# Split-precision projections in the gated cross-attention kernel: operand dtype and set of partial products

A Trainium2 kernel in raw Bass, reviewed for correctness before it was run.

## The reference

~~~python
import numpy as np
import jax
import jax.numpy as jnp
def _softmax(x, axis=-1):
    return jax.nn.softmax(x, axis=axis)
def _gelu(x):
    return jax.nn.gelu(x, approximate=True)
def _silu(x):
    return jax.nn.silu(x)
def _sigmoid(x):
    return jax.nn.sigmoid(x)
def _layernorm(x, axis=-1, eps=1e-05):
    m = jnp.mean(x, axis=axis, keepdims=True)
    v = jnp.var(x, axis=axis, keepdims=True)
    return (x - m) / jnp.sqrt(v + eps)
def _scatter_add(tgt, idx, src, axis=0):
    return tgt.at[idx].add(src)
def _segment_sum(src, seg, n):
    return jax.ops.segment_sum(src, seg, n)
kernel_name = 'mk_flamingo_gated_d1_seqx_r2_d109e3'
def setup_inputs(seed: int=0):
    np.random.seed(seed)
    _w = jnp.asarray
    def _rec_inputs():
        import jax
        import jax.numpy as jnp
        _rk = jax.random.key(seed)
        x = -0.000125 + 0.9999 * jax.random.normal(jax.random.fold_in(_rk, 1), (8, 512, 2048), jnp.float32)
        _lenS = 512 - jax.random.randint(jax.random.fold_in(_rk, 7), (8,), 0, max(1, 512 // 4) + 1, jnp.int32)
        _lenS2 = 512 - jax.random.randint(jax.random.fold_in(_rk, 8), (8,), 0, max(1, 512 // 4) + 1, jnp.int32)
        _ctx_4096P = jax.random.normal(jax.random.fold_in(_rk, 11), (8, 16, 2048), jnp.float32)
        _ctx_4096c = jax.random.dirichlet(jax.random.fold_in(_rk, 511), 0.3 * jnp.ones((16,), jnp.float32), (8, 512))
        _ctx_4096t = jnp.einsum('bsk,bkd->bsd', _ctx_4096c, _ctx_4096P)
        _ctx_4096t = _ctx_4096t * jax.lax.rsqrt(jnp.mean(jnp.square(_ctx_4096t)) + 1e-12) * 0.953939
        ctx_4096 = -1.52775e-05 + 0.999936 * (_ctx_4096t + 0.3 * jax.random.normal(jax.random.fold_in(_rk, 611), (8, 512, 2048), jnp.float32))
        _validS = jnp.arange(512)[None, :] < _lenS[:, None]
        _validS2 = jnp.arange(512)[None, :] < _lenS2[:, None]
        _causal = jnp.tril(jnp.ones((512, 512), dtype=bool))
        mask_Bx1x4096_ff1 = jnp.where(jnp.ones((8, 1, 2048), dtype=bool), 1.0, 0.0).astype(jnp.float32)
        _g = jax.random.normal(jax.random.fold_in(_rk, 9001), (2, 1), jnp.float32)
        _g = jnp.sign(_g) * jnp.maximum(jnp.abs(_g), 1.0) + (_g == 0) * 1.0
        g_xattn = _g[0]
        g_ffn = _g[1]
        return (x, ctx_4096, mask_Bx1x4096_ff1, g_xattn, g_ffn)
    x, ctx_4096, mask_Bx1x4096_ff1, g_xattn, g_ffn = _rec_inputs()
    def _L0_xattn_setup():
        import jax, jax.numpy as jnp
        import numpy as np
        W = 128
        H = 8
        D = 512
        DK = D // 2
        def _to_patches(x):
            b, d, s = x.shape
            np_ = s // W
            return x.reshape(b, d, np_, W).transpose(0, 2, 1, 3).reshape(b * np_, d, W)
        key = jax.random.key(seed)
        ks = jax.random.split(key, 10)
        B, S = (8, 2048)
        qk = jax.random.normal(ks[0], (B, D, S), dtype=jnp.float32)
        v = jax.random.normal(ks[1], (B, D, S), dtype=jnp.float32)
        masks = jnp.ones((B, 1, S), dtype=jnp.float32)
        sc = 1.0 / np.sqrt(D)
        Wq = jax.random.normal(ks[2], (DK, D), dtype=jnp.float32) * sc
        bq = jnp.zeros((DK,), dtype=jnp.float32)
        Wk = jax.random.normal(ks[3], (DK, D), dtype=jnp.float32) * sc
        bk = jnp.zeros((DK,), dtype=jnp.float32)
        Wv = jax.random.normal(ks[4], (DK, D), dtype=jnp.float32) * sc
        bv = jnp.zeros((DK,), dtype=jnp.float32)
        Wo = jax.random.normal(ks[5], (D, DK), dtype=jnp.float32) * (1.0 / np.sqrt(DK))
        bo = jnp.zeros((D,), dtype=jnp.float32)
        return dict(qk=qk, v=v, masks=masks, Wq=Wq, bq=bq, Wk=Wk, bk=bk, Wv=Wv, bv=bv, Wo=Wo, bo=bo)
    _L0_xattn_all = _L0_xattn_setup()
    _L0_xattn_in = {k: v for k, v in _L0_xattn_all.items() if k in ('Wq', 'bq', 'Wk', 'bk', 'Wv', 'bv', 'Wo', 'bo')}
    del _L0_xattn_all
    def _L0_ffn_setup():
        import jax, jax.numpy as jnp
        import numpy as np
        N_STREAMS = 4
        DIM = 512
        SINKHORN_ITERS = 50
        SINKHORN_TAU = 0.1
        RMS_EPS = 1.1920929e-07
        def sinkhorn_log(logits, num_iters=SINKHORN_ITERS, tau=SINKHORN_TAU):
            Z = logits / tau
            u0 = jnp.zeros(Z.shape[:-1], Z.dtype)
            v0 = jnp.zeros_like(u0)
            def step(carry, _):
                u, v = carry
                u = -jax.nn.logsumexp(Z + v[..., None, :], axis=-1)
                v = -jax.nn.logsumexp(Z + u[..., :, None], axis=-2)
                return ((u, v), None)
            (u, v), _ = jax.lax.scan(step, (u0, v0), None, length=num_iters)
            return jnp.exp(Z + u[..., :, None] + v[..., None, :])
        key = jax.random.key(seed)
        ks = jax.random.split(key, 6)
        B, T = (4, 1024)
        n, C = (N_STREAMS, DIM)
        wd = n * C
        x = jax.random.normal(ks[0], (B, T, wd), dtype=jnp.float32)
        W_res = 0.01 * jax.random.normal(ks[1], (n * n, wd), dtype=jnp.float32)
        W_pre = 0.01 * jax.random.normal(ks[2], (n, wd), dtype=jnp.float32)
        W_post = 0.01 * jax.random.normal(ks[3], (n, wd), dtype=jnp.float32)
        H_res_base = jnp.full((n, n), -0.5, dtype=jnp.float32)
        H_res_base = H_res_base.at[jnp.arange(n), jnp.arange(n)].set(0.0)
        H_pre_base = jnp.zeros((n,), dtype=jnp.float32).at[0].set(1.0)
        H_post_base = jnp.zeros((n,), dtype=jnp.float32)
        gate = jnp.array([5.0], dtype=jnp.float32)
        W_branch = 1.0 / np.sqrt(C) * jax.random.normal(ks[4], (C, C), dtype=jnp.float32)
        return {'x': x, 'W_res': W_res, 'W_pre': W_pre, 'W_post': W_post, 'H_res_base': H_res_base, 'H_pre_base': H_pre_base, 'H_post_base': H_post_base, 'gate': gate, 'W_branch': W_branch}
    _L0_ffn_all = _L0_ffn_setup()
    _L0_ffn_in = {k: v for k, v in _L0_ffn_all.items() if k in ('W_res', 'W_pre', 'W_post', 'H_res_base', 'H_pre_base', 'H_post_base', 'gate', 'W_branch')}
    del _L0_ffn_all
    return {'x': x, 'ctx_4096': ctx_4096, 'mask_Bx1x4096_ff1': mask_Bx1x4096_ff1, 'g_xattn': g_xattn, 'g_ffn': g_ffn, 'L0_xattn_Wq': _L0_xattn_in['Wq'], 'L0_xattn_bq': _L0_xattn_in['bq'], 'L0_xattn_Wk': _L0_xattn_in['Wk'], 'L0_xattn_bk': _L0_xattn_in['bk'], 'L0_xattn_Wv': _L0_xattn_in['Wv'], 'L0_xattn_bv': _L0_xattn_in['bv'], 'L0_xattn_Wo': _L0_xattn_in['Wo'], 'L0_xattn_bo': _L0_xattn_in['bo'], 'L0_ffn_W_res': _L0_ffn_in['W_res'], 'L0_ffn_W_pre': _L0_ffn_in['W_pre'], 'L0_ffn_W_post': _L0_ffn_in['W_post'], 'L0_ffn_H_res_base': _L0_ffn_in['H_res_base'], 'L0_ffn_H_pre_base': _L0_ffn_in['H_pre_base'], 'L0_ffn_H_post_base': _L0_ffn_in['H_post_base'], 'L0_ffn_gate': _L0_ffn_in['gate'], 'L0_ffn_W_branch': _L0_ffn_in['W_branch']}
def reference(x, ctx_4096, mask_Bx1x4096_ff1, g_xattn, g_ffn, L0_xattn_Wq, L0_xattn_bq, L0_xattn_Wk, L0_xattn_bk, L0_xattn_Wv, L0_xattn_bv, L0_xattn_Wo, L0_xattn_bo, L0_ffn_W_res, L0_ffn_W_pre, L0_ffn_W_post, L0_ffn_H_res_base, L0_ffn_H_pre_base, L0_ffn_H_post_base, L0_ffn_gate, L0_ffn_W_branch):
    import jax
    import jax.numpy as jnp
    def _L0_xattn_ref(qk, v, masks, Wq, bq, Wk, bk, Wv, bv, Wo, bo):
        import jax, jax.numpy as jnp
        import numpy as np
        W = 128
        H = 8
        D = 512
        DK = D // 2
        def _to_patches(x):
            b, d, s = x.shape
            np_ = s // W
            return x.reshape(b, d, np_, W).transpose(0, 2, 1, 3).reshape(b * np_, d, W)
        B, _, S = qk.shape
        np_ = S // W
        qp = _to_patches(qk)
        vp = _to_patches(v)
        mp = _to_patches(masks)
        q = jnp.einsum('ed,bdw->bew', Wq, qp) + bq[:, None]
        k = jnp.einsum('ed,bdw->bew', Wk, qp) + bk[:, None]
        val = jnp.einsum('ed,bdw->bew', Wv, vp) + bv[:, None]
        BN = q.shape[0]
        dh = DK // H
        qh = q.reshape(BN, H, dh, W)
        kh = k.reshape(BN, H, dh, W)
        vh = val.reshape(BN, H, dh, W)
        scores = jnp.einsum('bhdi,bhdj->bhij', qh, kh) / jnp.sqrt(jnp.asarray(dh, qh.dtype))
        scores = jnp.where(mp[:, :, None, :] > 0, scores, jnp.asarray(-1000000000.0, scores.dtype))
        attn = jax.nn.softmax(scores, axis=-1)
        o = jnp.einsum('bhij,bhdj->bhdi', attn, vh).reshape(BN, DK, W)
        o = jax.nn.gelu(o, approximate=False)
        out = jnp.einsum('de,bew->bdw', Wo, o) + bo[:, None]
        out = out.reshape(B, np_, D, W).transpose(0, 2, 1, 3).reshape(B, D, S)
        out = out * masks
        return out
    def _L0_ffn_ref(x, W_res, W_pre, W_post, H_res_base, H_pre_base, H_post_base, gate, W_branch):
        import jax, jax.numpy as jnp
        import numpy as np
        N_STREAMS = 4
        DIM = 512
        SINKHORN_ITERS = 50
        SINKHORN_TAU = 0.1
        RMS_EPS = 1.1920929e-07
        def sinkhorn_log(logits, num_iters=SINKHORN_ITERS, tau=SINKHORN_TAU):
            Z = logits / tau
            u0 = jnp.zeros(Z.shape[:-1], Z.dtype)
            v0 = jnp.zeros_like(u0)
            def step(carry, _):
                u, v = carry
                u = -jax.nn.logsumexp(Z + v[..., None, :], axis=-1)
                v = -jax.nn.logsumexp(Z + u[..., :, None], axis=-2)
                return ((u, v), None)
            (u, v), _ = jax.lax.scan(step, (u0, v0), None, length=num_iters)
            return jnp.exp(Z + u[..., :, None] + v[..., None, :])
        B, T, nC = x.shape
        n = N_STREAMS
        C = nC // n
        x_norm = x * jax.lax.rsqrt(jnp.mean(x * x, axis=-1, keepdims=True) + RMS_EPS)
        H_res_logits = (x_norm @ W_res.T).reshape(B, T, n, n) + H_res_base
        H_pre_logits = x_norm @ W_pre.T + H_pre_base
        H_post_logits = x_norm @ W_post.T + H_post_base
        H_res = sinkhorn_log(H_res_logits)
        H_pre = jax.nn.softmax(H_pre_logits, axis=-1)
        H_post = jax.nn.softmax(H_post_logits, axis=-1)
        g = jax.nn.sigmoid(gate)[0]
        I = jnp.eye(n, dtype=H_res.dtype)
        H_res = (1.0 - g) * I + g * H_res
        x_streams = x.reshape(B, T, n, C)
        x_pre = jnp.einsum('btnc,btn->btc', x_streams, H_pre)
        y = x_pre @ W_branch
        x_mixed = jnp.einsum('btij,btjc->btic', H_res, x_streams)
        y_distributed = jnp.einsum('btc,btn->btnc', y, H_post)
        return (x_mixed + y_distributed).reshape(B, T, nC)
    x = x + jnp.tanh(g_xattn[0]) * _L0_xattn_ref(_layernorm(x, axis=-1), ctx_4096, mask_Bx1x4096_ff1, L0_xattn_Wq, L0_xattn_bq, L0_xattn_Wk, L0_xattn_bk, L0_xattn_Wv, L0_xattn_bv, L0_xattn_Wo, L0_xattn_bo)
    x = x + jnp.tanh(g_ffn[0]) * _L0_ffn_ref(_layernorm(x, axis=-1), L0_ffn_W_res, L0_ffn_W_pre, L0_ffn_W_post, L0_ffn_H_res_base, L0_ffn_H_pre_base, L0_ffn_H_post_base, L0_ffn_gate, L0_ffn_W_branch)
    return x
_drawn_inputs = setup_inputs
def setup_inputs(seed=0):
    import zlib
    import numpy as np
    out = dict(_drawn_inputs(seed))
    spreads = {'L0_xattn_bq': (0.0, 0.8),
     'L0_xattn_bk': (0.0, 0.8),
     'L0_xattn_bv': (0.0, 0.1),
     'L0_xattn_bo': (0.0, 0.1),
     'L0_ffn_H_post_base': (0.0, 0.642)}
    factors = {}
    for name, (base, spread) in spreads.items():
        noise = np.random.default_rng([zlib.crc32(name.encode()), seed]).standard_normal(out[name].shape)
        drawn = base * np.exp(spread * noise) if base else spread * noise
        out[name] = jnp.asarray(drawn.astype(out[name].dtype))
    for name, factor in factors.items():
        out[name] = (out[name] * factor).astype(out[name].dtype)
    return out
~~~

## The kernel before

This version passed the check below.

Parts that the change does not touch are left out, as marked.

~~~python
from contextlib import ExitStack
import concourse.bass as bass
from concourse import mybir
F32 = mybir.dt.float32
BF16 = mybir.dt.bfloat16
ALU = mybir.AluOpType
ACT = mybir.ActivationFunctionType
AX = mybir.AxisListType
P = 128
B, D, S = 8, 512, 2048
W = 128
HEADS, DH = 8, 32
E = HEADS * DH
DT = D // P
ET = E // P
HPT = P // DH
CH = 4 * W
NC = S // CH
WPC = CH // W
UNITS = S // W * ET
UPC = UNITS // NC
WO_COLS = 512
NW = S // WO_COLS
SCALE = float(DH) ** -0.5
NEG = -float(2 ** 40)
LN_EPS = 1e-5
RMS_EPS = 1.1920929e-07
N = 4
C = S // N
NL = 32
ITERS = 50
TAU = 0.1
SEG = 10
FIRST_USES = [("v", 0, 0), ("v", 0, 1), ("q", 0, 0), ("q", 0, 1), ("k", 0, 0), ("k", 0, 1)]
PROJ_USES = list(FIRST_USES)
for _c in range(NC + 1):
    if _c + 1 < NC:
        PROJ_USES += [(kind, _c + 1, i) for kind in "qkv" for i in range(2)]
    if _c:
        PROJ_USES += [("o", _c - 1, t) for t in range(DT)]
USES = len(PROJ_USES)
OUTPUT_AT = 6
GELU_AT = 2
ROWS = 3 * DH
STACK_DMAS = 6 * HPT + 1
STACKED = 16 * STACK_DMAS
SC = S // P
RETURNS = range(SEG, ITERS, SEG)
SMALL = 10 + 3 * len(RETURNS)
DVE_ATT = 6
DVE_FFN = 355
def use(kind, c, i):
    return PROJ_USES.index((kind, c, i))
def uses_at(c):
    return [(kind, c + 1, i) for kind in "qkv" for i in range(2)]
def bcast(ap, axis, n):
    ap = ap.unsqueeze(axis)
    shape = list(ap.shape)
    shape[axis] = n
    return ap.broadcast_to(shape)
class Chain:
    def __init__(self, eng, sem, per_batch):
        self.eng, self.sem, self.per, self.n, self.base = eng, sem, per_batch, 0, 0
    def start(self, b):
        self.n, self.base = 0, b * self.per
    def link(self, ins):
        self.n += 1
        ins.then_inc(self.sem, 1)
        self.eng.wait_ge(self.sem, self.base + self.n)
    def end(self):
        assert self.n == self.per, (self.n, self.per)
def program(nc, x, ctx4, mask_bc, mask_t, gates, wq_t, bq, wk_t, bk, wv_t, bv, wo_t, bo, wf_t, base,
            w_branch, ident, stack_i, eye4, out):
    with ExitStack() as ctx:
        def sb(name, shape, dt=F32):
            return ctx.enter_context(nc.sbuf_tensor(name, shape, dt))
        def ps(name):
            return ctx.enter_context(nc.psum_tensor(name, [P, 512], F32))
        def sem(name):
            return ctx.enter_context(nc.semaphore(name))
        x2 = [sb("x_even", [P, DT, S]), sb("x_odd", [P, DT, S])]
        ctx_raw = sb("ctx_raw", [P, DT, CH])
        ctx_hl = sb("ctx_hl", [P, 2, DT, CH], BF16)
        x_hl = sb("x_hl", [P, 2, DT, CH], BF16)
        xn = sb("xn", [P, 2, CH])
        q_hl = sb("q_hl", [P, 2, ET, CH], BF16)
        k_hl = sb("k_hl", [P, 2, ET, CH], BF16)
        q_st = sb("q_st", [P, 2, ET, HPT, CH], BF16)
        k_st = sb("k_st", [P, 2, ET, HPT, CH], BF16)
        v_t = sb("v_t", [P, 2, WPC, E])
        probs = sb("probs", [P, 2, HPT * W])
        o_sb = sb("o_sb", [P, 2, ET, CH])
        g_sb = sb("g_sb", [P, 2, WO_COLS])
        maskbc = sb("maskbc", [P, S])
        neg_row = sb("neg_row", [1, 2, CH], BF16)
        maskt = sb("maskt", [P, S // W])
        key_bias = sb("key_bias", [P, S // W])
        wq = sb("wq", [P, 2, DT, E], BF16)
        wk = sb("wk", [P, 2, DT, E], BF16)
        wv = sb("wv", [P, 2, DT, E], BF16)
        wo = sb("wo", [P, 2, ET, D], BF16)
        w_raw = [x2[1][:, i // 2, i % 2 * (S // 2):(i % 2 + 1) * (S // 2)] for i in range(4)]
        wb = sb("wb", [P, C // P, C])
        wf = sb("wf", [P, SC, NL])
        bq_sb = sb("bq_sb", [P, ET])
        bk_sb = sb("bk_sb", [P, ET])
        bv_sb = sb("bv_sb", [P, ET])
        bo_sb = sb("bo_sb", [P, DT])
        base_sb = sb("base_sb", [P, NL])
        id_sb = sb("id_sb", [P, P])
        id_bf = sb("id_bf", [P, P], BF16)
        sti = sb("sti", [P, NL])
        eye_sb = sb("eye_sb", [P, N * N])
        eye_g = sb("eye_g", [P, N * N])
        gate_sb = sb("gate_sb", [P, 3])
        gt = sb("gt", [P, 8])
        ones = sb("ones", [P, P])
        spare = sb("spare", [P, 5])
        zero4 = sb("zero4", [P, HPT])
        csum = sb("csum", [P, NL])
        bn_a = sb("bn_a", [P, DT, 4, 6])
        mv_a = sb("mv_a", [P, DT, 2])
        ra = sb("ra", [P, 5, DT])
        negm = sb("negm", [P, 2, HPT])
        negm_hl = sb("negm_hl", [P, 2, 2, HPT], BF16)
        lnden = sb("lnden", [P, 2, P])
        rden = sb("rden", [P, 2, P])
        bn_b = sb("bn_b", [P, DT, 4, 6])
        mv_b = sb("mv_b", [P, DT, 2])
        rb = sb("rb", [P, 8, DT])
        xt_sb = sb("xt_sb", [P, 2, DT * P])
        wo_tmp = sb("wo_tmp", [P, 2, WO_COLS])
        logit = sb("logit", [P, DT, NL])
        soft = sb("soft", [P, DT, 2, N])
        smx = sb("smx", [P, DT * N])
        sln = sb("sln", [P, DT * N])
        zl = sb("zl", [P, DT, N, N])
        ke = sb("ke", [P, DT, N, N])
        kp = sb("kp", [P, DT, N, N])
        sa = sb("sa", [P, DT, N])
        sv = sb("sv", [P, DT, N])
        ssum = sb("ssum", [P, DT * N])
        cmat = sb("cmat", [P, DT, N, N])
        ccon = sb("ccon", [P, DT, N])
        pre = sb("pre", [P, DT, N])
        post = sb("post", [P, DT, N])
        xpre = xt_sb[:, 0]
        xpt = xt_sb[:, 1]
        lgs = xpt
        otile = sb("otile", [P, N, C])
        pr = [ps("pr0"), ps("pr1")]
        s_ps = ps("s_ps")
        st_ps = [ps("st0"), ps("st1")]
        av_ps = ps("av_ps")
        f0 = ps("f0")
        f1 = ps("f1")
        t_ps = [f0, s_ps]
        w_loaded = sem("w_loaded")
        x_loaded = [sem(f"x_loaded{t}") for t in range(DT)]
        ctx_loaded = sem("ctx_loaded")
        stack_loaded = [sem(f"stack_loaded{i}") for i in range(2)]
        negrow_ready = sem("negrow_ready")
        w_split = sem("w_split")
        ctx_hi = sem("ctx_hi")
# ... lines 165 to 171 left out
        gelu_hi = sem("gelu_hi")
        maskbc_loaded = sem("maskbc_loaded")
        maskt_loaded = sem("maskt_loaded")
        zeroed = sem("zeroed")
        consts_ready = sem("consts_ready")
        csum_full = sem("csum_full")
        gates_act = sem("gates_act")
        setup_done = sem("setup_done")
        var_ready = sem("var_ready")
        rs_act = sem("rs_act")
        xstat_ready = sem("xstat_ready")
        proj_full = sem("proj_full")
        qk_ready = sem("qk_ready")
        v_ready = sem("v_ready")
        wo_read = sem("wo_read")
        s_full = sem("s_full")
        max_done = sem("max_done")
        st_full = sem("st_full")
        exp_done = sem("exp_done")
        av_full = sem("av_full")
        ln_done = sem("ln_done")
        rden_done = sem("rden_done")
        o_done = sem("o_done")
        gelu_done = sem("gelu_done")
        x1_added = sem("x1_added")
        mask_ready = sem("mask_ready")
        t_full = sem("t_full")
        t_copied = sem("t_copied")
        lg_full = sem("lg_full")
        lg_copied = sem("lg_copied")
        sel_full = sem("sel_full")
        small_req = sem("small_req")
        small_done = sem("small_done")
        xp_first = sem("xp_first")
        xpre_ready = sem("xpre_ready")
        xt_full = sem("xt_full")
        xt_copied = sem("xt_copied")
        y_full = sem("y_full")
        coef_ready = sem("coef_ready")
        acc_ready = sem("acc_ready")
        out_ready = sem("out_ready")
        out_stored = [sem(f"out_stored{i}") for i in range(2)]
        dve_setup = sem("dve_setup")
        dve_att = sem("dve_att")
        dve_ffn = sem("dve_ffn")
        xr = x.rearrange("b (t p) s -> b t p s", p=P)
        cr = ctx4.rearrange("b (t p) s -> b p t s", p=P)
        outr = out.rearrange("b (t p) s -> b t p s", p=P)
        WEIGHTS = [
            *((dst.rearrange("p (t e) -> p t e", t=src.shape[0] // P), src.rearrange("(t p) e -> p t e", p=P))
              for dst, src in zip(w_raw, (wq_t, wk_t, wv_t, wo_t))),
            (wb[:], w_branch.rearrange("(t p) e -> p t e", p=P)), (wf[:], wf_t.rearrange("(t p) e -> p t e", p=P)),
            (bq_sb[:], bq), (bk_sb[:], bk), (bv_sb[:], bv), (bo_sb[:], bo), (base_sb[:], base),
            (id_sb[:], ident), (sti[:], stack_i), (eye_sb[:], eye4), (gate_sb[:], gates),
        ]
        SINK_PER_STEP = 3
        XPRE_STEPS = [16, 19, 22, 25]
        OUT_STEPS = [[k + 3, k + 4] for k in XPRE_STEPS]
        STEPS = UNITS + 2
        XSTAT_AT = 2
        T_FIRST = 8
        block = ctx.enter_context(nc.Block())
        def o_part(et, w, m):
            both = o_sb[:, w % 2, et, :].bitcast(BF16)
            return both[:, m * WO_COLS:(m + 1) * WO_COLS]
        @block.sync
        def _(sp):
            for dst, src in WEIGHTS:
                sp.dma_start(dst, src).then_inc(w_loaded, 16)
            def load_x(b, t, into):
                sp.dma_start(x2[into][:, t, :], xr[bass.ds(b, 1), t].rearrange("o p s -> (o p) s")).then_inc(x_loaded[t], 16)
            def load_ctx(b, c):
                sp.dma_start(ctx_raw[:], cr[bass.ds(b, 1), :, :, c * CH:(c + 1) * CH]
                             .rearrange("o p t s -> (o p) t s")).then_inc(ctx_loaded, 16)
            def load_masks(b):
                sp.dma_start(maskbc[:], mask_bc[bass.ds(b, 1), :].broadcast_to([P, S])).then_inc(maskbc_loaded, 16)
                sp.dma_start(maskt[:], mask_t[bass.ds(b, 1)].rearrange("o p w -> (o p) w")).then_inc(maskt_loaded, 16)
            def stack(b, c, dst, blocks):
                for r, (src, part) in enumerate(blocks):
                    for h in range(HPT):
                        sp.dma_start(dst[r * DH:(r + 1) * DH, c % 2, :, h, :],
                                     src[h * DH:(h + 1) * DH, part, :, :]).then_inc(stack_loaded[c % 2], 16)
            def body(b, turn, more, first=False):
                for c in range(NC):
                    sp.wait_ge(qk_ready, b * (4 * NC) + 4 * c + 2)
                    stack(b, c, q_st, ((q_hl, 0), (q_hl, 1), (q_hl, 0)))
                    sp.wait_ge(qk_ready, b * (4 * NC) + 4 * c + 4)
                    stack(b, c, k_st, ((k_hl, 0), (k_hl, 0), (k_hl, 1)))
                    sp.wait_ge(negrow_ready, b * NC + c + 1)
                    sp.dma_start(k_st[ROWS:ROWS + 1, c % 2].rearrange("p t h j -> p (t h) j"),
                                 bcast(neg_row[:, c % 2, :], 1, HEADS)).then_inc(stack_loaded[c % 2], 16)
                    if c < NC - 2:
                        sp.wait_ge(ctx_split, b * NC + c + 2)
                        load_ctx(b, c + 2)
                    if c == NC - 2 and more:
                        sp.wait_ge(ctx_split, b * NC + NC)
                        load_ctx(b + 1, 0)
                if more:
                    for t in range(DT):
                        if not first:
                            sp.wait_ge(out_ready, (b - 1) * (2 * DT) + 2 * (t + 1))
                        load_x(b + 1, t, 1 - turn)
                    sp.wait_ge(wo_read, (b + 1) * (DT * NW))
                    load_masks(b + 1)
                    sp.wait_ge(ctx_split, (b + 1) * NC + 1)
                    load_ctx(b + 1, 1)
            load_ctx(0, 0)
            for t in range(DT):
                load_x(0, t, 0)
            load_masks(0)
            sp.wait_ge(ctx_split, 1)
            load_ctx(0, 1)
            sp.wait_ge(setup_done, 2)
            sp.wait_ge(w_split, 5)
            body(0, 0, True, first=True)
            with sp.Fori(0, B // 2 - 1) as both:
                b = 2 * both + 1
                body(b, 1, True)
                body(b + 1, 0, True)
            body(B - 1, 1, False)
        @block.gpsimd
        def _(pool):
            pool.memset(q_st[ROWS:ROWS + 1], 1.0).then_inc(zeroed, 1)
            pool.wait_ge(zeroed, 1)
            pool.memset(spare[:, 2:3], 0.0).then_inc(zeroed, 1)
            pool.wait_ge(zeroed, 2)
            def split_ctx(b, c):
                for t in range(DT):
                    pool.wait_ge(ctx_hi, b * (NC * DT) + c * DT + t + 1)
                    ins = nc.gpsimd.tensor_tensor(ctx_hl[:, 1, t, :], ctx_raw[:, t, :], ctx_hl[:, 0, t, :],
                                                  ALU.subtract)
                ins.then_inc(ctx_split, 1)
            def split_x(b, c, t, xa, first=False):
                n = c * DT + t
                if n == 0:
                    pool.wait_ge(xstat_ready, b + 1)
                    nc.gpsimd.tensor_tensor(spare[:, 4:5], spare[:, 2:3], spare[:, 2:3], ALU.add)
                nc.gpsimd.tensor_scalar(xn[:, n % 2, :], xa[:, t, c * CH:(c + 1) * CH],
                                        ra[:, 2, t:t + 1], ra[:, 4, t:t + 1], ALU.mult, ALU.add
                                        ).then_inc(x_norm, 1)
                pool.wait_ge(x_norm, b * (NC * DT) + n + 1)
                pool.wait_ge(x_hi, b * (NC * DT) + n + 1)
                if not (first and n == 0):
                    pool.wait_ge(x_split, b * (NC * DT) + n)
                nc.gpsimd.tensor_tensor(x_hl[:, 1, t, :], xn[:, n % 2, :], x_hl[:, 0, t, :], ALU.subtract
                                        ).then_inc(x_split, 1)
            def split_max(b, u, first):
# ... lines 319 to 328 left out
                cols = xa[:, t, w * WO_COLS:(w + 1) * WO_COLS]
                pool.wait_ge(wo_read, b * (DT * NW) + n + 1)
                nc.gpsimd.tensor_tensor(cols, cols, wo_tmp[:, n % 2, :], ALU.add).then_inc(x1_added, 1)
            def store(bf, t, pair):
                pool.wait_ge(out_ready, bf * (2 * DT) + 2 * t + pair + 1)
                half = slice(2 * pair * C, 2 * (pair + 1) * C)
                pool.dma_start(outr[bass.ds(bf, 1), t, :, half].rearrange("o p s -> (o p) s"),
                               otile[:, 2 * pair:2 * pair + 2, :].rearrange("p n c -> p (n c)")
                               ).then_inc(out_stored[pair], 16)
            def body(b, turn, att, ffn, more=True, first=False):
                bf, xa = b - 1, x2[turn]
                if att:
                    for t in range(DT):
                        split_x(b, 0, t, xa, first)
                    split_ctx(b, 1)
                    for t in range(DT):
                        split_x(b, 1, t, xa)
                for k in range(STEPS):
                    if att:
                        if k < UNITS:
                            split_max(b, k, first)
                        c, r = divmod(k, UPC)
                        if c + 2 < NC:
                            if r >= 4:
                                split_x(b, c + 2, r - 4, xa)
                            if r == 6:
                                split_ctx(b, c + 2)
                        if more and c + 2 == NC and r == 7:
                            split_ctx(b + 1, 0)
                        if 0 < c < NC and r >= OUTPUT_AT:
                            for t in range(2 * (r - OUTPUT_AT), 2 * (r - OUTPUT_AT) + 2):
                                add_attention(b, c - 1, t, xa)
                    if ffn:
                        for t in range(DT):
                            for pair in range(2):
                                if k == OUT_STEPS[t][pair]:
                                    store(bf, t, pair)
                if att:
                    for t in range(DT):
                        add_attention(b, NC - 1, t, xa)
            split_ctx(0, 0)
            body(0, 0, True, False, first=True)
            with pool.Fori(0, B // 2 - 1) as both:
                b = 2 * both + 1
                body(b, 1, True, True)
                body(b + 1, 0, True, True)
            body(B - 1, 1, True, True, more=False)
            body(B, 0, False, True, more=False)
            for pair in range(2):
                pool.wait_ge(out_stored[pair], 16 * DT * B)
        @block.tensor
        def _(pe):
            def pr_free(b, n):
                if n < 2:
                    pe.wait_ge(wo_read, b * (DT * NW) - 1 + n)
                else:
                    kind, c, i = PROJ_USES[n - 2]
                    if kind == "v":
                        pe.wait_ge(v_ready, b * (2 * NC) + 2 * c + i + 1)
                    elif kind == "o":
                        pe.wait_ge(wo_read, b * (DT * NW) + c * DT + i + 1)
                    else:
                        pe.wait_ge(qk_ready, b * (4 * NC) + 4 * c + 2 * "qk".index(kind) + i + 1)
            PARTS = ((0, 0), (0, 1), (1, 0), (1, 1))
            def project(b, kind, c, i, first):
                n = use(kind, c, i)
                if not (first and n < 2):
                    pr_free(b, n)
                bank = pr[n % 2]
                if kind in "qk":
                    if i == 0 and kind == "q":
                        pe.wait_ge(x_split, b * (NC * DT) + (c + 1) * DT)
                    w = {"q": wq, "k": wk}[kind]
                    for t in range(DT):
                        for a, m in PARTS:
                            ins = nc.tensor.matmul(bank[:], w[:, a, t, i * P:(i + 1) * P], x_hl[:, m, t, :],
                                                   start=(t == 0 and a + m == 0), stop=(t == DT - 1 and a + m == 2))
                else:
                    if i == 0:
                        pe.wait_ge(ctx_split, b * NC + c + 1)
                    for j in range(2):
                        win = slice((2 * i + j) * W, (2 * i + j + 1) * W)
                        for t in range(DT):
                            for a, m in PARTS:
                                ins = nc.tensor.matmul(bank[:, j * E:(j + 1) * E], ctx_hl[:, a, t, win],
                                                       wv[:, m, t, :],
                                                       start=(t == 0 and a + m == 0), stop=(t == DT - 1 and a + m == 2))
                ins.then_inc(proj_full, 1)
            def place(u):
                c, r = divmod(u, UPC)
                return c, r // ET, r % ET
            def scores(b, u, first):
                c, w, et = place(u)
                if u % UPC == 0:
                    pe.wait_ge(stack_loaded[c % 2], b * (STACKED * NC // 2) + STACKED * (c // 2 + 1))
                if not (first and u == 0):
                    pe.wait_ge(max_done, b * UNITS + u)
                win = slice(w * W, (w + 1) * W)
                for h in range(HPT):
                    ins = nc.tensor.matmul(s_ps[:, h * W:(h + 1) * W], q_st[0:ROWS + 1, c % 2, et, h, win],
                                           k_st[0:ROWS + 1, c % 2, et, h, win], start=True, stop=True)
                ins.then_inc(s_full, 1)
            def scores_t(b, u, first):
                c, w, et = place(u)
                if not (first and u < 2):
                    pe.wait_ge(exp_done, b * UNITS + u - 1)
                win = slice(w * W, (w + 1) * W)
                bank = st_ps[u % 2]
                pe.wait_ge(max_split, b * UNITS + u + 1)
                for h in range(HPT):
                    part = bank[:, h * W:(h + 1) * W]
                    nc.tensor.matmul(part, k_st[0:ROWS, c % 2, et, h, win], q_st[0:ROWS, c % 2, et, h, win],
                                     start=True, stop=False)
                    for m in range(2):
                        ins = nc.tensor.matmul(part, negm_hl[:, u % 2, m, h:h + 1].broadcast_to([P, P]), id_bf[:],
                                               start=False, stop=(m == 1))
                ins.then_inc(st_full, 1)
            def values(b, u, first):
                c, w, et = place(u)
                pe.wait_ge(exp_done, b * UNITS + u + 1)
                if u % UPC == 0:
                    pe.wait_ge(v_ready, b * (2 * NC) + 2 * c + 2)
                if not (first and u == 0):
                    pe.wait_ge(o_done, b * UNITS + u)
                for h in range(HPT):
                    rows = slice(h * DH, (h + 1) * DH)
                    nc.tensor.matmul(av_ps[rows, 0:W], v_t[:, c % 2, w, et * P + h * DH:et * P + (h + 1) * DH],
                                     probs[:, u % 2, h * W:(h + 1) * W], start=True, stop=True)
                for h in range(HPT):
                    rows = slice(h * DH, (h + 1) * DH)
                    ins = nc.tensor.matmul(av_ps[rows, W:2 * W], ones[:, 0:DH],
                                           probs[:, u % 2, h * W:(h + 1) * W], start=True, stop=True)
                ins.then_inc(av_full, 1)
            def output(b, w, t):
                n = use("o", w, t)
                pr_free(b, n)
                if t == 0:
                    pe.wait_ge(gelu_done, b * (ET * NW) + ET * (w + 1))
                for et in range(ET):
                    for a, m in PARTS:
                        ins = nc.tensor.matmul(pr[n % 2][:], wo[:, a, et, t * P:(t + 1) * P], o_part(et, w, m),
                                               start=(et == 0 and a + m == 0), stop=(et == ET - 1 and a + m == 2))
                ins.then_inc(proj_full, 1)
            def transpose_x(bf, k, xb):
                if k % (CH // P) == 0:
                    pe.wait_ge(x1_added, bf * (DT * NW) + DT * (k // (CH // P) + 1))
                if k >= 2:
                    pe.wait_ge(t_copied, bf * SC + k - 1)
                for t in range(DT):
                    ins = nc.tensor.transpose(t_ps[k % 2][:, t * P:(t + 1) * P], xb[:, t, k * P:(k + 1) * P], id_sb[:])
                ins.then_inc(t_full, 1)
            def logits(bf, k):
                pe.wait_ge(t_copied, bf * SC + k + 1)
                g = k % 4
                nc.tensor.matmul(f1[g * NL:(g + 1) * NL, :], wf[:, k, :], xt_sb[:, k % 2, :],
                                 start=(k < 4), stop=(k >= SC - 4)).then_inc(lg_full, 1)
            def select(bf):
                pe.wait_ge(lg_copied, bf + 1)
                pe.wait_ge(t_copied, (bf + 1) * SC)
                for t in range(DT):
                    ins = nc.tensor.matmul(f0[:, t * NL:(t + 1) * NL], lgs[:, t * P:(t + 1) * P], sti[:],
                                           start=True, stop=True)
                ins.then_inc(sel_full, 1)
            def transpose_pre(bf, t):
                pe.wait_ge(xpre_ready, bf * DT + t + 1)
                if t:
                    pe.wait_ge(xt_copied, bf * DT + t)
                for j in range(C // P):
                    ins = nc.tensor.transpose(f0[:, j * P:(j + 1) * P], xpre[:, j * P:(j + 1) * P], id_sb[:])
                ins.then_inc(xt_full, 1)
            def branch(bf, t):
                pe.wait_ge(xt_copied, bf * DT + t + 1)
                if t:
                    pe.wait_ge(out_ready, bf * (2 * DT) + 2 * t)
                for j in range(C // P):
                    ins = nc.tensor.matmul(f1[:], xpt[:, j * P:(j + 1) * P], wb[:, j, :],
                                           start=(j == 0), stop=(j == C // P - 1))
                ins.then_inc(y_full, 1)
            def body(b, turn, att, ffn, first=False):
                bf, xb = b - 1, x2[1 - turn]
                if att:
                    project(b, *FIRST_USES[0], first)
                    project(b, *FIRST_USES[1], first)
                for j in range(SC):
                    if att and j == T_FIRST:
                        for i in range(2, 6):
                            project(b, *FIRST_USES[i], first)
                    if ffn:
                        transpose_x(bf, j, xb)
                        if j:
                            logits(bf, j - 1)
                if ffn:
                    logits(bf, SC - 1)
                    select(bf)
                for k in range(STEPS):
                    if att:
                        if k < UNITS:
                            scores(b, k, first)
                        if 1 <= k <= UNITS:
                            scores_t(b, k - 1, first)
                        if k >= 2:
                            values(b, k - 2, first)
                        c, r = divmod(k, UPC)
                        if c + 1 < NC and r < 6:
                            project(b, *uses_at(c)[r], first)
# ... lines 534 to 551 left out
            body(0, 0, True, False, first=True)
            with pe.Fori(0, B // 2 - 1) as both:
                b = 2 * both + 1
                body(b, 1, True, True)
                body(b + 1, 0, True, True)
# ... lines 557 to 559 left out
        def _(act):
# ... lines 561 to 573 left out
            def hi_ctx(b, c, first=False):
# ... lines 575 to 579 left out
                for t in range(DT):
                    nc.scalar.activation(ctx_hl[:, 0, t, :], ctx_raw[:, t, :], ACT.Copy).then_inc(ctx_hi, 1)
            def hi_x(b, c, t, xa):
                if c == 0 and t == 0:
                    act.wait_ge(xstat_ready, b + 1)
                if c and t == 0:
                    act.wait_ge(proj_full, b * USES + use("k", c - 1, 1) + 1)
                nc.scalar.activation(x_hl[:, 0, t, :], xa[:, t, c * CH:(c + 1) * CH], ACT.Identity,
                                     bias=ra[:, 4, t:t + 1], scale=ra[:, 2, t:t + 1]).then_inc(x_hi, 1)
            def xstat(b):
# ... lines 590 to 615 left out
            def exp_scores(b, u, first):
                g = u // ET
                act.wait_ge(st_full, b * UNITS + u + 1)
                if not (first and u < 2):
# ... lines 620 to 630 left out
            def gelu(b, c, first):
                nc.scalar.preload_act_table_set("gelu_and_others")
                act.wait_ge(o_done, b * UNITS + UPC * (c + 1))
                for et in range(ET):
                    n = c * ET + et
                    if not (first and c == 0):
                        act.wait_ge(gelu_done, b * (ET * NW) + n - 1)
                    nc.scalar.activation(g_sb[:, n % 2, :], o_sb[:, c % 2, et, :], ACT.Gelu,
                                         bias=bv_sb[:, et:et + 1]).then_inc(gelu_hi, 1)
                    act.wait_ge(gelu_hi, b * (2 * ET * NW) + 2 * n + 1)
                    nc.scalar.activation(o_part(et, c, 0), g_sb[:, n % 2, :], ACT.Copy).then_inc(gelu_hi, 1)
                nc.scalar.preload_act_table_set("natural_log_exp_and_others")
            def copy_t(bf, k):
# ... lines 644 to 742 left out
            act.wait_ge(setup_done, 1)
            for dst, src in zip((wq, wk, wv, wo), w_raw):
                nc.scalar.activation(dst[:, 0].rearrange("p t e -> p (t e)"), src, ACT.Copy).then_inc(w_split, 1)
            nc.scalar.activation(id_bf[:], id_sb[:], ACT.Copy).then_inc(w_split, 1)
            nc.scalar.preload_act_table_set("natural_log_exp_and_others")
            hi_ctx(0, 0, True)
            body(0, 0, True, False, first=True)
            with act.Fori(0, B // 2 - 1) as both:
                b = 2 * both + 1
                body(b, 1, True, True)
                body(b + 1, 0, True, True)
# ... lines 754 to 756 left out
        def _(dve):
# ... lines 758 to 785 left out
            def low_qk(b, kind, c, i, first):
# ... lines 787 to 793 left out
                if m % 4 == 3:
                    nc.vector.tensor_scalar(neg_row[:, c % 2, :], maskbc[0:1, c * CH:(c + 1) * CH], 0.0, NEG,
                                            ALU.is_le, ALU.mult).then_inc(negrow_ready, 1)
            def maximum(b, u, first):
# ... lines 798 to 802 left out
            def divide(b, u, first):
                g, et = divmod(u, ET)
                dve.wait_ge(rden_done, b * UNITS + u + 1)
                c, window = divmod(g, WPC)
                if u % UPC == 0 and not (first and c < 2):
                    last = use("o", c - 2, DT - 1) if c >= 2 else use("o", NC + c - 2, DT - 1) - USES
                    dve.wait_ge(proj_full, b * USES + last + 1)
                nc.vector.tensor_tensor(o_sb[:, c % 2, et, window * W:(window + 1) * W], av_ps[:, 0:W], rden[:, u % 2, :], ALU.mult
                                        ).then_inc(o_done, 1)
            def read_wo(b, w, t, first):
# ... lines 813 to 929 left out
            def make_out(bf, t, pair, xb):
# ... lines 931 to 944 left out
                ins.then_inc(out_ready, 1)
            def low_gelu(b, w, et):
                n = w * ET + et
                dve.wait_ge(gelu_hi, b * (2 * ET * NW) + 2 * n + 2)
                nc.vector.tensor_tensor(o_part(et, w, 1), g_sb[:, n % 2, :], o_part(et, w, 0), ALU.subtract
                                        ).then_inc(gelu_done, 1)
            def body(b, turn, att, ffn, more=True, first=False):
# ... lines 952 to 967 left out
                for k in range(STEPS):
# ... lines 969 to 978 left out
                    if att:
# ... lines 980 to 982 left out
                        if 0 < c < NC and r == GELU_AT:
                            for et in range(ET):
                                low_gelu(b, c - 1, et)
                        if 0 < c < NC and r >= OUTPUT_AT:
                            for t in range(2 * (r - OUTPUT_AT), 2 * (r - OUTPUT_AT) + 2):
# ... lines 988 to 998 left out
                if att:
                    for et in range(ET):
                        low_gelu(b, NC - 1, et)
                    for t in range(DT):
                        read_wo(b, NC - 1, t, first)
# ... lines 1004 to 1017 left out
            nc.vector.memset(spare[:, 0:1], 0.0).then_inc(setup_done, 1)
            for n, (dst, src) in enumerate(zip((wq, wk, wv, wo), w_raw)):
                dve.wait_ge(w_split, n + 1)
                ins = nc.vector.tensor_tensor(dst[:, 1].rearrange("p t e -> p (t e)"), src,
# ... lines 1022 to 1025 left out
            body(0, 0, True, False, first=True)
            with dve.Fori(0, B // 2 - 1) as both:
                b = 2 * both + 1
                body(b, 1, True, True)
                body(b + 1, 0, True, True)
            body(B - 1, 1, True, True, more=False)
            body(B, 0, False, True, more=False)
_OUTS = [((B, D, S), "float32")]
def kernel(x, ctx_4096, mask_Bx1x4096_ff1, g_xattn, g_ffn, L0_xattn_Wq, L0_xattn_bq, L0_xattn_Wk, L0_xattn_bk,
# ... lines 1035 to 1037 left out
    import concourse.bacc as _bacc
    from concourse import mybir as _mybir
    from concourse.bass_utils import run_bass_kernel_spmd as _run
    A = np.asarray
# ... lines 1042 to 1045 left out
    ordered = [
        A(x), A(ctx_4096), mask, mask.reshape(B, S // W, W).transpose(0, 2, 1),
        np.concatenate([rows(g_xattn), rows(g_ffn), rows(L0_ffn_gate)], axis=1),
        A(L0_xattn_Wq).T, A(L0_xattn_bq).reshape(ET, P).T, A(L0_xattn_Wk).T, A(L0_xattn_bk).reshape(ET, P).T,
        A(L0_xattn_Wv).T, A(L0_xattn_bv).reshape(ET, P).T, A(L0_xattn_Wo).T, A(L0_xattn_bo).reshape(DT, P).T,
        np.concatenate([A(L0_ffn_W_res), A(L0_ffn_W_pre), A(L0_ffn_W_post), pad], axis=0).T,
        np.concatenate([rows(L0_ffn_H_res_base), rows(L0_ffn_H_pre_base), rows(L0_ffn_H_post_base),
                        np.zeros((P, NL - N * N - 2 * N), np.float32)], axis=1),
        A(L0_ffn_W_branch), np.eye(P, dtype=np.float32), np.tile(np.eye(NL, dtype=np.float32), (4, 1)),
# ... lines 1055 to 1058 left out
    for i, a in enumerate(ordered):
        a = np.ascontiguousarray(a)
        arrays[f"in_{i}_dram"] = a
        args.append(nc.dram_tensor(f"in_{i}_dram", a.shape, _mybir.dt.from_np(a.dtype), kind="ExternalInput").ap())
    for i, (shape, dtype) in enumerate(_OUTS):
        dt = _mybir.dt.from_np(np.dtype(dtype))
        args.append(nc.dram_tensor(f"out_{i}_dram", shape, dt, kind="ExternalOutput").ap())
    program(nc, *args)
# ... lines 1067 to 1069 left out
~~~

## The change

The q, k, v and output projections multiply fp32 operands as a high and a low 16-bit part. The change stores those parts as fp16 instead of bf16. Each part then carries up to 11 significant bits, and the low-by-low product becomes small enough to be dropped. TensorE issues three matmuls per contraction tile instead of four, with the same buffers and semaphores. The score path keeps bf16, since it must hold the large mask constant.

~~~diff
--- before.py
+++ after.py
@@ -2,8 +2,9 @@
 import concourse.bass as bass
 from concourse import mybir
 F32 = mybir.dt.float32
 BF16 = mybir.dt.bfloat16
+FP16 = mybir.dt.float16
 ALU = mybir.AluOpType
 ACT = mybir.ActivationFunctionType
 AX = mybir.AxisListType
 P = 128
@@ -79,10 +80,10 @@
         def sem(name):
             return ctx.enter_context(nc.semaphore(name))
         x2 = [sb("x_even", [P, DT, S]), sb("x_odd", [P, DT, S])]
         ctx_raw = sb("ctx_raw", [P, DT, CH])
-        ctx_hl = sb("ctx_hl", [P, 2, DT, CH], BF16)
-        x_hl = sb("x_hl", [P, 2, DT, CH], BF16)
+        ctx_hl = sb("ctx_hl", [P, 2, DT, CH], FP16)
+        x_hl = sb("x_hl", [P, 2, DT, CH], FP16)
         xn = sb("xn", [P, 2, CH])
         q_hl = sb("q_hl", [P, 2, ET, CH], BF16)
         k_hl = sb("k_hl", [P, 2, ET, CH], BF16)
         q_st = sb("q_st", [P, 2, ET, HPT, CH], BF16)
@@ -94,12 +95,12 @@
         maskbc = sb("maskbc", [P, S])
         neg_row = sb("neg_row", [1, 2, CH], BF16)
         maskt = sb("maskt", [P, S // W])
         key_bias = sb("key_bias", [P, S // W])
-        wq = sb("wq", [P, 2, DT, E], BF16)
-        wk = sb("wk", [P, 2, DT, E], BF16)
-        wv = sb("wv", [P, 2, DT, E], BF16)
-        wo = sb("wo", [P, 2, ET, D], BF16)
+        wq = sb("wq", [P, 2, DT, E], FP16)
+        wk = sb("wk", [P, 2, DT, E], FP16)
+        wv = sb("wv", [P, 2, DT, E], FP16)
+        wo = sb("wo", [P, 2, ET, D], FP16)
         w_raw = [x2[1][:, i // 2, i % 2 * (S // 2):(i % 2 + 1) * (S // 2)] for i in range(4)]
         wb = sb("wb", [P, C // P, C])
         wf = sb("wf", [P, SC, NL])
         bq_sb = sb("bq_sb", [P, ET])
@@ -231,9 +232,9 @@
         XSTAT_AT = 2
         T_FIRST = 8
         block = ctx.enter_context(nc.Block())
         def o_part(et, w, m):
-            both = o_sb[:, w % 2, et, :].bitcast(BF16)
+            both = o_sb[:, w % 2, et, :].bitcast(FP16)
             return both[:, m * WO_COLS:(m + 1) * WO_COLS]
         @block.sync
         def _(sp):
             for dst, src in WEIGHTS:
@@ -388,9 +389,9 @@
                     elif kind == "o":
                         pe.wait_ge(wo_read, b * (DT * NW) + c * DT + i + 1)
                     else:
                         pe.wait_ge(qk_ready, b * (4 * NC) + 4 * c + 2 * "qk".index(kind) + i + 1)
-            PARTS = ((0, 0), (0, 1), (1, 0), (1, 1))
+            PARTS = ((0, 0), (0, 1), (1, 0))
             def project(b, kind, c, i, first):
                 n = use(kind, c, i)
                 if not (first and n < 2):
                     pr_free(b, n)
@@ -401,9 +402,9 @@
                     w = {"q": wq, "k": wk}[kind]
                     for t in range(DT):
                         for a, m in PARTS:
                             ins = nc.tensor.matmul(bank[:], w[:, a, t, i * P:(i + 1) * P], x_hl[:, m, t, :],
-                                                   start=(t == 0 and a + m == 0), stop=(t == DT - 1 and a + m == 2))
+                                                   start=(t == 0 and a + m == 0), stop=(t == DT - 1 and a == 1))
                 else:
                     if i == 0:
                         pe.wait_ge(ctx_split, b * NC + c + 1)
                     for j in range(2):
@@ -411,9 +412,9 @@
                         for t in range(DT):
                             for a, m in PARTS:
                                 ins = nc.tensor.matmul(bank[:, j * E:(j + 1) * E], ctx_hl[:, a, t, win],
                                                        wv[:, m, t, :],
-                                                       start=(t == 0 and a + m == 0), stop=(t == DT - 1 and a + m == 2))
+                                                       start=(t == 0 and a + m == 0), stop=(t == DT - 1 and a == 1))
                 ins.then_inc(proj_full, 1)
             def place(u):
                 c, r = divmod(u, UPC)
                 return c, r // ET, r % ET
@@ -466,9 +467,9 @@
                     pe.wait_ge(gelu_done, b * (ET * NW) + ET * (w + 1))
                 for et in range(ET):
                     for a, m in PARTS:
                         ins = nc.tensor.matmul(pr[n % 2][:], wo[:, a, et, t * P:(t + 1) * P], o_part(et, w, m),
-                                               start=(et == 0 and a + m == 0), stop=(et == ET - 1 and a + m == 2))
+                                               start=(et == 0 and a + m == 0), stop=(et == ET - 1 and a == 1))
                 ins.then_inc(proj_full, 1)
             def transpose_x(bf, k, xb):
                 if k % (CH // P) == 0:
                     pe.wait_ge(x1_added, bf * (DT * NW) + DT * (k // (CH // P) + 1))
~~~

## The check

The check is the build for the chip, then a run in the instruction-level simulator with its race detector on. The run must end, and the outputs must be finite and agree with the reference within bounds. The ways it can end:

A. it passes
B. a data race: two accesses to the same memory (SBUF, PSUM or DRAM) that nothing orders, a PSUM bank conflict among them
C. a semaphore race: a wait that different increments can meet, or an increment or clear that is not ordered with a wait and can change what the wait sees
D. deadlock or hang: instructions wait on each other for ever, whether the build finds the cycle, the simulator stops, or the run times out
E. NaN or inf turns up in an output or on the way
F. wrong values: finite, but they differ from the reference by more than the check allows
G. a read of memory that was never written or still holds another tile's data, or an access out of bounds
H. the build refuses the kernel: no space, an operand or instruction that the hardware rules do not allow, or a check of the builder such as low-precision accumulation
I. the chip stops the program with an error

## The review, before the run

**Accumulation flags.** This is the first thing that dropping a product can break.
- `PARTS` is now `((0, 0), (0, 1), (1, 0))`. The group opens at `t == 0 and a + m == 0`, which is still the first matmul.
- The old closing test `a + m == 2` would never be true now. All three users (q/k, v, output) were changed to `a == 1`, which only the last pair `(1, 0)` meets, at the last `t` or `et`. Each group has one start and one stop.
- In the v branch the two column halves of a bank run one after the other. The second start clears written-bits only after the first group is complete.

**Semaphores.** `ins.then_inc(proj_full, 1)` still hangs on the last matmul of each use, so there is one increment per projection. `USES`, `wo_read`, `qk_ready`, `v_ready` and `gelu_done` counts do not depend on the length of `PARTS`. No wait counts the individual matmuls of these projections.

**Ordering of operands.**
- The low halves of the activations are still read, by `(0, 1)` and `(1, 0)`, behind the same waits: `x_split` for q (k follows in PE order), `ctx_split` for v, `gelu_done` for output.
- Reuse of `x_hl` waits for `proj_full` of `use("k", c - 1, 1)`, whose increment follows every read.
- `divide` waits for the last output projection before it reuses an `o_sb` half. Fewer matmuls weaken none of these edges.

**Layout.** fp16 and bf16 are both two bytes, so SBUF use, alignment and strides are unchanged. `o_part` turns 512 fp32 words into 1024 fp16 elements. The halves `[0:512]` and `[512:1024]` cover the same bytes as before.

**Dtype pairs in matmul.**
- q/k: `wq`/`wk` with `x_hl`, both fp16.
- v: `ctx_hl` with `wv`, both fp16.
- output: `wo` with `o_part`, both fp16.
- scores: `q_st` with `k_st`, still bf16. `negm_hl` with `id_bf`, still bf16.
- The stacking DMAs copy bf16 `q_hl`/`k_hl` to bf16 `q_st`/`k_st`, so no cast appears on the sync queue.
- PSUM outputs stay fp32. The fp16 writes by ScalarE, VectorE and GpSimd all go to SBUF. The subtractions are elementwise, so no low-precision reduction appears.

**Range.** fp16 overflows at 65504. The fp16 tensors hold normalised x, a context of about unit scale, weights near 0.044 (0.0625 for `wo`) and gelu outputs of order one or less. `NEG = -2**40` goes into `neg_row` and `k_st`, which stay bf16, and into no fp16 tensor. No inf can arise.

**Precision.** This place deserves the least trust, because fp16 low parts are often subnormal.
- A weight in [2^-5, 2^-4) has a high-part error of at most 2^-16, below the smallest normal 2^-14.
- With gradual underflow the low part is accurate to 2^-25 absolute, about 2^-20 of the weight. The bf16 pair gave roughly 2^-17, so this is better.
- For x near 1 the residual error is also about 2^-25.
- The dropped low-by-low term is at most about 2^-24 relative per product.
- If fp16 subnormals were flushed, the weights would fall back to plain fp16, about 2^-12 relative. That might still pass, and nothing shown suggests flushing.

**High and low consistency.** ScalarE forms the high part with one fused multiply-add. GpSimd forms `xn` with a multiply and an add. The low part is `xn` minus the stored high part, so a last-bit difference is absorbed.

**Uninitialised reads.** Both halves of every weight are still written through `dst[:, 0]` and `dst[:, 1]` before use. No buffer lost its writer.

Chances: A 93%, B 1%, C 0.5%, D 0.5%, E 0.5%, F 2.5%, G 0.5%, H 1.5%, I 0%.

Forecast: A

## The result

The version passed the check.

## Why

**Accumulation groups.** `PARTS = ((0, 0), (0, 1), (1, 0))` leaves three products per contraction tile. A q or k use now issues 4 × 3 = 12 matmuls where it had 16, a v use 24 where it had 32, and an output use 6 where it had 8. The opening test `a + m == 0` still picks the first matmul. The old closing test `a + m == 2` would match no remaining pair, so all three call sites were moved to `a == 1`, which only `(1, 0)` meets. Each group therefore has one start, on its first matmul, and one stop, on its last.

Had one site kept the old test, its groups would never have been marked closed. The Trainium skill's "PSUM — Partial Sum Buffer" page says the last-matmul flag has no observable effect on hardware; what the build or simulator would say is not run.

**Reordering the pairs** so that `(0, 0)` did not come first would have been worse. The start flag makes its matmul overwrite, so earlier products would be lost. Not run.

**Semaphore counts.** `ins.then_inc(proj_full, 1)` stands after the loops and hangs on the last matmul of a use. A batch still gives `USES` = 6 + 18 + 16 = 40 increments. No wait counts single products.

**Operand ordering.** The low halves are still read, in `(0, 1)` and `(1, 0)`, so every old producer wait for the activations' low halves is still needed and still present: `x_split`, `ctx_split`, `gelu_done`. Release is by `proj_full`, as in `hi_x` (`use("k", c - 1, 1)`) and in `divide`. It follows the last read of the use.

**Layout.** Both formats are two bytes wide. `o_part` still cuts 512 fp32 words into halves `[0:512]` and `[512:1024]`. Its writers on ScalarE and VectorE and its reader on TensorE all go through this one function, so they changed together.

**Dtype boundary.** Each changed matmul has fp16 on both sides. `q_hl`, `k_hl`, `q_st`, `k_st`, `neg_row`, `negm_hl` and `id_bf` all stay bf16. Changing `q_hl` alone would have made the stacking DMAs on the sync queue into casts, which the skill's "DMA: Bandwidth & Descriptors" page allows only from GpSimd.

**Range.** `NEG` = −2^40 is far beyond fp16, and it goes into no fp16 tensor. The inputs make the mask all ones, so `is_le` gives 0 and `NEG` is multiplied by zero. The pass does not exercise a masked key.

**Precision.** fp16 carries 11 significant bits, so a high part in the normal range is off by at most about 2^-11 relative. The dropped low-by-low product is then at most about 2^-22 of the full product. With bf16 parts the same omission would cost up to about 2^-16; that variant is not run. Small weights push their low parts into the fp16 subnormals. If subnormals are kept, the absolute error there is at most 2^-25, better than the bf16 pair for weights near 2^-5.

**Not settled.** The pass gives no error size and no bound. It does not show how much margin was gained or lost, nor whether the simulator keeps or flushes subnormal low parts. Most of the VectorE and ScalarE bodies are left out, so their unchanged waits rest on the earlier pass.

## On a chip

Whether the TensorE and the elementwise engines of the chip keep fp16 subnormals is stated nowhere in the material shown, and the low parts of the weights depend on it. If they were flushed, those weights would lose their low part and be good only to about 2^-11 relative. Whether the outputs would then stay within bounds is not run.

## The review in hindsight

The forecast was right. The step that decided it was checking the closing flag at all three call sites against the shortened `PARTS`, then finding that `proj_full` still fires once per use. Following each dtype across the boundary to `q_st`, `k_st` and `neg_row` closed another serious doubt; precision kept the largest share of the remaining chance.

Three of the precision figures are too small. The review bounds the dropped term by "at most about 2^-24 relative per product" and puts plain fp16 at "about 2^-12 relative". Its own line on weights, an error of 2^-16 on values from 2^-5, gives 2^-11, so the product bound is 2^-22.

For x near 1 it says the residual error is "also about 2^-25". For x in [1, 2) the low part can reach 2^-11, where fp16 spacing is 2^-22, so the residual can reach 2^-23. The corrected product bound and the corrected residual remain well below the bf16 pair's 2^-17, so those two slips do not move the conclusion. The plain fp16 figure of 2^-11 is well above 2^-17, and it matters only if subnormals are flushed.

The range paragraph could also have noted that the mask is all ones in these inputs, so `NEG` never takes effect in the run.

## What to carry to other kernels

When a list of partial products is shortened, re-evaluate every start and stop condition that was written in terms of its indices, at each loop that uses the list. When split operands change format, follow the new dtype to each matmul partner, bitcast and DMA, and stop it before any tensor that holds a constant outside its range. Compute the dropped term from the half-ulp of the format: 2^-11 relative for normal fp16 values makes a low-by-low product of 2^-22, while bf16 gives 2^-16.
